# A change to a kernel

A Trainium2 kernel in raw Bass. Each change is traced through the code before it is run; then its result is given, and at the end why.

## The inputs

From the reference program:

~~~python
kernel_name = 'mk_adj_resnorm_d1_adj_r2_fb9445'
_drawn_inputs = setup_inputs
def setup_inputs(seed: int=0):
    np.random.seed(seed)
    _w = jnp.asarray
    def _rec_inputs():
        import jax
        import jax.numpy as jnp
        _gk = jax.random.key(seed)
        x = -9.806e-05 + 1 * jax.random.normal(jax.random.fold_in(_gk, 1), (4096, 64), jnp.float32)
        _w = (1.0 + jnp.arange(4096, dtype=jnp.float32)) ** (-0.5)
        _w = _w / _w.mean()
        _pij = jnp.clip(0.000488281 * _w[:, None] * _w[None, :], 0.0, 1.0)
        _a = jax.random.uniform(jax.random.fold_in(_gk, 2), (4096, 4096)) < _pij
        adj = _a.astype(jnp.int32)
        return (x, adj)
    x, adj = _rec_inputs()
    def _L0_gnn_setup():
        import jax, jax.numpy as jnp
        import numpy as np
        ALPHA = 0.2
        NEG_BIG = -9000000000000000.0
        key = jax.random.key(seed)
        k1, k2, k3, k4, k5 = jax.random.split(key, 5)
        N, M, F_in, F_out = (4096, 4096, 64, 64)
        item_embs = jax.random.normal(k1, (N, F_in), dtype=jnp.float32)
        entity_embs = jax.random.normal(k2, (M, F_in), dtype=jnp.float32)
        adj = jax.random.randint(k3, (N, M), 0, 2, dtype=jnp.int32)
        W = jax.random.normal(k4, (F_in, F_out), dtype=jnp.float32)
        a = jax.random.normal(k5, (2 * F_out, 1), dtype=jnp.float32)
        return {'item_embs': item_embs, 'entity_embs': entity_embs, 'adj': adj, 'W': W, 'a': a}
    _L0_gnn_all = _L0_gnn_setup()
    _L0_gnn_in = {k: v for k, v in _L0_gnn_all.items() if k in ('entity_embs', 'W', 'a')}
    del _L0_gnn_all
    return {'x': x, 'adj': adj, 'L0_gnn_entity_embs': _L0_gnn_in['entity_embs'], 'L0_gnn_W': _L0_gnn_in['W'], 'L0_gnn_a': _L0_gnn_in['a']}
def setup_inputs(seed=0):
    import zlib
    import numpy as np
    out = dict(_drawn_inputs(seed))
    spreads = {}
    factors = {}
    for name, (base, spread) in spreads.items():
        noise = np.random.default_rng([zlib.crc32(name.encode()), seed]).standard_normal(out[name].shape)
        drawn = base * np.exp(spread * noise) if base else spread * noise
        out[name] = jnp.asarray(drawn.astype(out[name].dtype))
    for name, factor in factors.items():
        out[name] = (out[name] * factor).astype(out[name].dtype)
    return out
~~~

## The kernel

This version passes the check below. Parts that the changes do not touch are left out, as marked.

~~~python
import numpy as np
import concourse.bass as bass
from concourse import mybir
from contextlib import ExitStack
P = 128
N, M, F = 4096, 4096, 64
SIZES = (4, 8, 8, 8, 4)
T = max(SIZES)
NG = len(SIZES)
TILE0 = [sum(SIZES[:g]) for g in range(NG)]
NT = N // P
NB = M // P
STEPS = NG * NB
PAIRS = STEPS // 2
GROUP_PAIRS = NB // 2
CHUNK = 4
CHUNKS = STEPS // CHUNK
LATE = NB // CHUNK - 1
RAWS = 5
RING = 44
SLOTS = 5
XS = 4
LAG = 3
TURNED = 4
CODES = 32
SPAN = 128.0
FLOOR = 100.0
LN2 = 0.6931471805599453
Q = 32
QUADS = P // Q
ALPHA = 0.2
CLEAR = 120.0
LEVELS = 84
ONE = 48
EPS = 1e-5
HIST_LAG = 3
HIST_END = 22
ACC_AT = 2
TURN_SUMS_AT = 5
TURN_BACK_AT = 10
ELU_AT = 14
SQUARE_AT = 21
HIST_COPY_AT = 23
SPREAD_AT = 24
DECODE_AT = 27
ROW_AT = 27
DROW_AT = 28
FEATURES_AT = 11
NONE_AT = (27, 29)
RESCALE_AT = 30
NONE = 40
FINISH_AT = {7: 0, 13: 1, 17: 2, 18: 3, 19: 4, 20: 5, 24: 6, 25: 7}
ROWS = N // 512
CODES_AT = 7
def attention_layernorm(nc, x, adj, ent_blocks, turned_in, weights_in, out):
    fp32, bf16, i32 = mybir.dt.float32, mybir.dt.bfloat16, mybir.dt.int32
    fp8, u8, u16, i16 = mybir.dt.float8e3, mybir.dt.uint8, mybir.dt.uint16, mybir.dt.int16
    ALU, ACT, AX = mybir.AluOpType, mybir.ActivationFunctionType, mybir.AxisListType
    def rows(a, g):
        part = a[P * TILE0[g]:P * (TILE0[g] + SIZES[g]), :]
        return part.rearrange("(p t) m -> p t m", p=P)
    ctx = ExitStack()
    with ctx:
        def sb(name, shape, dt):
            return ctx.enter_context(nc.sbuf_tensor(name, shape, dt))
        def ps(name, shape, dt):
            return ctx.enter_context(nc.psum_tensor(name, shape, dt))
        def sem(name):
            return ctx.enter_context(nc.semaphore(name))
        raw = sb("raw", [P, RAWS, T, P * CHUNK], fp8)
        mask = sb("mask", [P, RING // 2, P * T], u16)
        pb = sb("pb", [P, N], fp32)
        ent_sb = sb("ent_sb", [P, NB, F], fp32)
        x_sb = sb("x_sb", [P, NT, F], fp32)
        wts = sb("wts", [P, SLOTS, P * T], fp32)
        xm = sb("xm", [P, XS // 2, P * T], u16)
        drow = sb("drow", [P, 2, P * T], bf16)
        codes = sb("codes", [P, NB, CODES], bf16)
        ident = sb("ident", [P, P], bf16)
        w_sb = sb("w_sb", [F, 2 * F + 2], fp32)
        wa_row = sb("wa_row", [P, 2, F], fp32)
        onesf = sb("onesf", [P, P], fp32)
        identf = sb("identf", [P, P], fp32)
        stack = sb("stack", [P, 2, CODES], fp32)
        steps_k = sb("steps_k", [P, CODES], fp32)
        steps_key = sb("steps_key", [P, CODES], fp32)
        code_bias = sb("code_bias", [P, 1], fp32)
        above = sb("above", [P, T, CODES], fp32)
        acc_sb = sb("acc_sb", [P, P * T // 2], fp32)
        wsum_sb = sb("wsum_sb", [P, 2 * P], fp32)
        qcol = sb("qcol", [P, NB], fp32)
        qneg = sb("qneg", [P, NB], fp32)
        place = sb("place", [P, NB], fp32)
        q_bend = sb("q_bend", [P, NB], fp32)
        q_bias = sb("q_bias", [P, NB], fp32)
        qm = sb("qm", [P, 2], fp32)
        q_two = sb("q_two", [2, 1], fp32)
        q_diag = sb("q_diag", [2, 2], fp32)
        qg = sb("qg", [P, 2], fp32)
        p_top = sb("p_top", [P, 1], fp32)
# ... lines 101 to 120 left out
        p_scale = sb("p_scale", [P, 1], fp32)
# ... lines 122 to 126 left out
        ent_part = sb("ent_part", [P, F], fp32)
# ... lines 128 to 136 left out
        ent_wa2 = wts[:, 0:2, :].rearrange("p s (b f) -> p (s b) f", f=F)
        offs = wts[:, 2, 0:NB * CODES].rearrange("p (b k) -> p b k", k=CODES)
        a_rep = wts[0:F, 4, 0:2 * P].rearrange("f (k m) -> f k m", k=2)
        hist_sb = acc_sb
        pairs = [ps(f"pairs{i}", [P, P * T], bf16) for i in range(TURNED)]
        acc = [ps(f"acc{i}", [P, 512], fp32) for i in range(2)]
        hist = ps("hist", [P, 512], fp32)
        misc = ps("misc", [P, 512], fp32)
        row_ps = misc[:, :].bitcast(bf16)
        w_in = sem("w_in")
        ent_in = sem("ent_in")
        adj_in = [sem(f"adj_in{i}") for i in range(RAWS)]
        late_in = sem("late_in")
        x_in = sem("x_in")
        out_done = sem("out_done")
        ident_done = sem("ident_done")
        iota_done = sem("iota_done")
        stack_done = sem("stack_done")
        const_done = sem("const_done")
        wa_mm = sem("wa_mm")
        wa_done = sem("wa_done")
        rep_done = sem("rep_done")
        qcol_step = sem("qcol_step")
        qm_done = sem("qm_done")
        qm_mm = sem("qm_mm")
        q_two_done = sem("q_two_done")
        q_diag_done = sem("q_diag_done")
        qg_mm = sem("qg_mm")
        qg_done = sem("qg_done")
        q_step = sem("q_step")
        offs_done = sem("offs_done")
        codes_done = sem("codes_done")
        pcol_step = sem("pcol_step")
        p_mm = sem("p_mm")
        p_rows = sem("p_rows")
        p_top_done = sem("p_top_done")
        p_top_mm = sem("p_top_mm")
        p_all_done = sem("p_all_done")
        p_all_mm = sem("p_all_mm")
        shift_step = sem("shift_step")
        bias_done = sem("bias_done")
        part_done = sem("part_done")
        none_done = sem("none_done")
        none_mm = sem("none_mm")
        pair_mm = sem("pair_mm")
# ... lines 182 to 209 left out
        def cols(g):
            return P * SIZES[g]
        def half(g):
            return SIZES[g] // 2
        def fourth(g):
            return -(-SIZES[g] // QUADS)
        def fourths(g):
            return [(k, t, min(fourth(g), SIZES[g] - t)) for k, t in enumerate(range(0, SIZES[g], fourth(g)))]
        def features_at(g, t):
            at = P * (t % half(g)) + F * (t // half(g))
            return slice(at, at + F)
        def none_half(g):
            return e[:, :, :].rearrange("p t f -> p (t f)")[:, 0:P * half(g)]
        def made_by(s):
            if s < 0:
                return GROUP_PAIRS
            first = NB - (RING - NB)
            return min(PAIRS, (s + RING) // 2 if s >= first else GROUP_PAIRS + GROUP_PAIRS * s // first)
        def slot(j):
            return j % (RING // 2)
        def mask_made(engine, j):
            engine.wait_ge(mask_done, j + 1)
        def half_of(pair_tile, dtype, k, at, n):
            return pair_tile[:, at:at + n].bitcast(dtype).rearrange("p (n h) -> p n h", h=2)[:, :, k]
        def load_entities(engine, k):
            src = ent_blocks.rearrange("(p h) (r c) f -> h c p r f", h=2, c=2)
            for c in range(2):
                dst = ent_sb[c * P // 2:(c + 1) * P // 2, :, :].rearrange("p (r h) f -> p r h f", h=2)
                engine.dma_start(dst[:, :, k, :], src[k, c]).then_inc(ent_in, 16)
        @block.sync
        def _(sp):
            sp.dma_start(w_sb[:, :], weights_in).then_inc(w_in, 16)
            load_entities(sp, 0)
            sp.wait_ge(ent_in, 64)
            for g in range(NG):
                sp.dma_start(x_sb[:, TILE0[g]:TILE0[g] + SIZES[g], :], rows(x, g)).then_inc(x_in, 16)
            for g in range(NG):
                if g < NG - 1:
                    sp.wait_ge(y_done, g + 1)
                else:
                    sp.wait_ge(last_done, 1)
                sp.dma_start(rows(out, g), y[:, 0:SIZES[g], :]).then_inc(out_done, 16)
            sp.wait_ge(out_done, 16 * NG)
        @block.gpsimd
        def _(pool):
            def load(n):
                g, c = divmod(n, NB // CHUNK)
                if n >= RAWS:
                    pool.wait_ge(pair_mm, (n - RAWS + 1) * CHUNK // 2)
                first = CHUNK // 2 if n == LATE else CHUNK
                pool.dma_start(raw[:, n % RAWS, 0:SIZES[g], 0:P * first],
                               rows(adj, g)[:, :, P * CHUNK * c:P * (CHUNK * c + first)]).then_inc(adj_in[n % RAWS], 16)
                if n == LATE:
                    pool.dma_start(raw[:, n % RAWS, 0:SIZES[g], P * first:P * CHUNK],
                                   rows(adj, g)[:, :, P * (CHUNK * c + first):P * CHUNK * (c + 1)]).then_inc(late_in, 16)
            def deviation(g):
                n = SIZES[g]
                pool.wait_ge(var_done, g + 1)
                pool.tensor_tensor(rstd[:, 0:n], var[:, 0:n], mhalf[:, 0:n], ALU.pow).then_inc(rstd_done, 1)
            load(0)
            pool.iota(steps_k[:, :], [[1, CODES]], base=0, channel_multiplier=0,
                      allow_small_or_imprecise_dtypes=True).then_inc(iota_done, 1)
            pool.memset(ident[:, :], 0.0).then_inc(ident_done, 1)
            pool.memset(identf[:, :], 0.0).then_inc(ident_done, 1)
            pool.wait_ge(ident_done, 2)
            pool.affine_select(out=identf[:, :], in_=identf[:, :], compare_op=ALU.not_equal, fill=1.0,
                               base=0, pattern=[[-1, P]], channel_multiplier=1).then_inc(ident_done, 1)
            pool.affine_select(out=ident[:, :], in_=ident[:, :], compare_op=ALU.not_equal, fill=1.0,
                               base=0, pattern=[[-1, P]], channel_multiplier=1).then_inc(ident_done, 1)
            for n in range(1, RAWS):
                load(n)
            deviations = 0
            for n in range(RAWS, CHUNKS):
                load(n)
                if n == (NB * (deviations + 1) + 28 + RING) // CHUNK + RAWS - 1:
                    deviation(deviations)
                    deviations += 1
            for g in range(deviations, NG):
                deviation(g)
        @block.scalar
        def _(act):
            load_entities(act, 1)
            act.wait_ge(const_done, 2)
            act.activation(rstd[:, :], mhalf[:, :], ACT.Exp)
            def p_row(c):
                act.wait_ge(p_mm, c + 1)
                if c == 0:
                    act.wait_ge(bias_done, 3)
                act.activation(pb[:, 512 * c:512 * c + 512], acc[c % 2][:, :], ACT.Copy, scale=p_scale[:, :]).then_inc(p_rows, 1)
            def store_pair(j):
                i = 2 * j
                act.wait_ge(pair_mm, j + 1)
                if i >= RING:
                    act.wait_ge(x_done, (i - RING) // 2 + 1)
                n = cols(i // NB)
                act.copy(mask[:, slot(j), 0:n].bitcast(i32), pairs[j % TURNED][:, 0:n].bitcast(i32)).then_inc(mask_done, 1)
            def copy_hist(g):
                n = P * half(g)
                act.wait_ge(hist_mm, GROUP_PAIRS * (g + 1))
                if g >= 2:
                    act.wait_ge(turn_back_mm, g - 1)
                act.activation(hist_sb[:, 0:n], hist[:, 0:n], ACT.Copy).then_inc(hist_copied, 1)
            def weights(g, b):
                i = NB * g + b
                part = wts[:, i % SLOTS, 0:cols(g)]
                act.wait_ge(z_done, i + 1)
                act.activation(part, part, ACT.Exp, bias=q_bias[:, b:b + 1], scale=unit[:, :]).then_inc(w_done, 1)
            def elu(g):
                n = SIZES[g]
                act.wait_ge(att_done, g + 1)
                act.activation(e[:, 0:n, :], y[:, 0:n, :], ACT.Exp).then_inc(elu_done, 1)
            def features(g):
                act.wait_ge(turn_back_mm, g + 1)
                act.wait_ge(sums_taken, g + 1)
                if g:
                    act.wait_ge(out_done, 16 * g)
                for t in range(SIZES[g]):
                    ins = act.activation(y[:, t, :], misc[:, features_at(g, t)], ACT.Copy, scale=total[:, t:t + 1])
                ins.then_inc(feats_taken, 1)
            def rescale(g):
                act.wait_ge(rstd_done, g + 1)
                for t in range(SIZES[g]):
                    ins = act.activation(y[:, t, :], y[:, t, :], ACT.Copy, scale=rstd[:, t:t + 1])
                ins.then_inc(y_done, 1)
            def none_rows(g, k):
                n = P * half(g)
                if k:
                    act.wait_ge(none_mm, 2 * g + 1)
                elif g:
                    act.wait_ge(var_done, g)
                act.activation(none_half(g), drow[:, g % 2, n * k:n * k + n], ACT.Relu, scale=2.0 ** (1 - NONE),
                               bias=minus_one[:, :]).then_inc(none_done, 1)
            def squares(g):
                n = SIZES[g]
                act.wait_ge(centred, g + 1)
                act.activation(e[:, 0:n, :], y[:, 0:n, :], ACT.Square).then_inc(square_done, 1)
            def take_row(g):
                act.wait_ge(row_mm, g + 1)
                if g >= 2:
                    act.wait_ge(x_done, GROUP_PAIRS * (g - 1))
                act.activation(drow[:, g % 2, 0:cols(g)], row_ps[:, 0:cols(g)], ACT.Copy).then_inc(drow_done, 1)
            def take_acc(g):
                act.wait_ge(w_used, NB * (g + 1))
                if g:
                    act.wait_ge(turn_back_mm, g)
                act.wait_ge(spread_mm, min(g + 2, NG))
                rows_of_sums = Q * len(fourths(g))
                features_taken = act.activation(acc_sb[:, 0:P * half(g)], acc[0][:, 0:P * half(g)], ACT.Copy)
                if g + 1 < NG:
                    act.activation(wsum_sb[0:rows_of_sums, 0:P * fourth(g)], acc[1][0:rows_of_sums, 0:P * fourth(g)],
                                   ACT.Copy).then_inc(acc_free, 1)
                else:
                    features_taken.then_inc(acc_free, 1)
            for j in range(GROUP_PAIRS):
                store_pair(j)
                if j == CODES_AT:
                    act.wait_ge(offs_done, 2)
                    act.activation(codes[:, :, :], offs, ACT.Exp, bias=code_bias[:, :], scale=SPAN * LN2).then_inc(codes_done, 1)
                if j == GROUP_PAIRS - 2:
                    p_row(0)
            copy_hist(0)
            for c in range(1, ROWS):
                p_row(c)
            act.wait_ge(bias_done, 3)
            for g in range(NG):
                for b in range(NB):
                    s = NB * g + b
                    if g and b == ACC_AT:
                        take_acc(g - 1)
                    if g + 1 < NG and b == DROW_AT:
                        take_row(g + 1)
                    for j in range(made_by(s - 1), made_by(s)):
# ... lines 382 to 399 left out
        def _(dve):
# ... lines 401 to 404 left out
            dve.memset(share[:, :], M / P).then_inc(const_done, 1)
            dve.wait_ge(const_done, 1)
            dve.wait_ge(w_in, 16)
            dve.tensor_tensor(a_rep[:, :, :], onesf[0:F, :].unsqueeze(1).to_broadcast([F, 2, P]),
                              w_sb[:, 2 * F:2 * F + 2].unsqueeze(2).to_broadcast([F, 2, P]), ALU.mult).then_inc(rep_done, 1)
            dve.wait_ge(wa_mm, 1)
            dve.tensor_copy(wa_row[:, :, :], acc[0][:, 0:2 * F].rearrange("p (k f) -> p k f", f=F)).then_inc(wa_done, 1)
            dve.wait_ge(wa_done, 1)
            def q_columns():
                dve.wait_ge(ent_in, 64)
                dve.tensor_tensor(ent_wa2[:, :, :], ent_sb[:, :, :], wa_row[:, 1, :].unsqueeze(1).to_broadcast([P, NB, F]),
                                  ALU.mult).then_inc(qcol_step, 1)
                dve.wait_ge(qcol_step, 1)
                dve.tensor_reduce(qcol[:, :], ent_wa2[:, :, :], AX.X, ALU.add).then_inc(qcol_step, 1)
                dve.wait_ge(qcol_step, 2)
                dve.tensor_reduce(qm[:, 0:1], qcol[:, :], AX.X, ALU.max).then_inc(qm_done, 1)
                dve.tensor_scalar(qneg[:, :], qcol[:, :], -1.0, None, ALU.mult).then_inc(qcol_step, 1)
                dve.wait_ge(qcol_step, 3)
                dve.tensor_reduce(qm[:, 1:2], qneg[:, :], AX.X, ALU.max).then_inc(qm_done, 1)
            def q_scale():
                dve.wait_ge(qm_mm, 1)
                dve.tensor_reduce(q_two[:, :], misc[0:2, 0:P], AX.X, ALU.max).then_inc(q_two_done, 1)
                dve.wait_ge(q_two_done, 1)
                dve.wait_ge(ident_done, 3)
                dve.tensor_scalar(q_diag[:, :], identf[0:2, 0:2], q_two[:, :], None, ALU.mult).then_inc(q_diag_done, 1)
                dve.wait_ge(qg_mm, 1)
                dve.tensor_copy(qg[:, :], misc[:, P:P + 2]).then_inc(qg_done, 1)
                dve.wait_ge(qg_done, 1)
                dve.tensor_tensor(qabs[:, :], qg[:, 0:1], qg[:, 1:2], ALU.max)
                dve.tensor_tensor(qrange[:, :], qg[:, 0:1], qg[:, 1:2], ALU.add).then_inc(q_step, 1)
                dve.wait_ge(q_step, 1)
                dve.tensor_scalar(margin[:, :], qrange[:, :], 0.01, 1e-6, ALU.mult, ALU.add).then_inc(q_step, 1)
                dve.wait_ge(q_step, 2)
                dve.scalar_tensor_tensor(margin[:, :], qabs[:, :], 1e-4, margin[:, :], ALU.mult, ALU.add).then_inc(q_step, 1)
                dve.wait_ge(q_step, 3)
                dve.tensor_tensor(qmin_neg[:, :], qg[:, 1:2], margin[:, :], ALU.add)
                dve.scalar_tensor_tensor(qrange[:, :], margin[:, :], 2.0, qrange[:, :], ALU.mult, ALU.add).then_inc(q_step, 1)
                dve.wait_ge(q_step, 4)
                dve.tensor_scalar(qstep[:, :], qrange[:, :], 1.0 / (CODES * SPAN), None, ALU.mult)
                dve.tensor_scalar(qrange[:, :], qrange[:, :], 1.0 / CODES, None, ALU.mult).then_inc(q_step, 1)
                dve.wait_ge(q_step, 5)
                dve.reciprocal(qinv[:, :], qrange[:, :])
                dve.scalar_tensor_tensor(qbase[:, :], qstep[:, :], FLOOR - 127.0, qmin_neg[:, :], ALU.mult,
                                         ALU.subtract).then_inc(q_step, 1)
                dve.wait_ge(q_step, 6)
                dve.tensor_scalar(key_slope[:, 0:1], qstep[:, :], -1.0, None, ALU.mult)
                dve.tensor_scalar(key_slope[:, 1:2], qstep[:, :], -ALPHA, None, ALU.mult)
                dve.tensor_scalar(place[:, :], qcol[:, :], qmin_neg[:, :], qinv[:, :], ALU.add, ALU.mult).then_inc(q_step, 1)
                dve.wait_ge(q_step, 7)
                dve.wait_ge(iota_done, 1)
                dve.tensor_tensor(offs, place[:, :].unsqueeze(2).to_broadcast([P, NB, CODES]),
                                  steps_k[:, :].unsqueeze(1).to_broadcast([P, NB, CODES]), ALU.subtract).then_inc(offs_done, 1)
                dve.wait_ge(offs_done, 1)
                dve.tensor_scalar(offs, offs, 1.0, None, ALU.min).then_inc(offs_done, 1)
                dve.tensor_scalar(steps_key[:, :], steps_k[:, :], SPAN, None, ALU.mult)
                for c in range(2):
                    dve.tensor_tensor(stack[:, c, :], identf[:, 2 * Q * c:2 * Q * c + Q], identf[:, 2 * Q * c + Q:2 * Q * c + 2 * Q],
                                      ALU.add).then_inc(stack_done, 1)
            def p_columns():
                dve.wait_ge(x_in, 16 * NG)
                dve.tensor_tensor(x_wa1[:, :, :], x_sb[:, :, :], wa_row[:, 0, :].unsqueeze(1).to_broadcast([P, NT, F]),
                                  ALU.mult).then_inc(pcol_step, 1)
                dve.wait_ge(pcol_step, 1)
                dve.tensor_reduce(pcol[:, :], x_wa1[:, :, :], AX.X, ALU.add).then_inc(pcol_step, 1)
                dve.wait_ge(pcol_step, 2)
                dve.tensor_reduce(p_top[:, :], pcol[:, :], AX.X, ALU.max).then_inc(p_top_done, 1)
            def p_highest():
                dve.wait_ge(p_top_mm, 1)
                dve.tensor_reduce(p_all[0:1, :], misc[0:1, 320:320 + P], AX.X, ALU.max).then_inc(p_all_done, 1)
            def find_shift():
                dve.wait_ge(p_all_mm, 1)
                dve.tensor_scalar(reach[:, :], misc[:, 448:449], qg[:, 0:1], 0.0, ALU.add, ALU.max).then_inc(shift_step, 1)
                dve.tensor_scalar(shift[:, :], qg[:, 0:1], ALPHA, CLEAR, ALU.mult, ALU.add).then_inc(shift_step, 1)
                dve.wait_ge(shift_step, 2)
                dve.scalar_tensor_tensor(shift[:, :], reach[:, :], 1 - ALPHA, shift[:, :], ALU.mult, ALU.add).then_inc(shift_step, 1)
                dve.wait_ge(shift_step, 3)
                dve.tensor_scalar(q_bias[:, :], qcol[:, :], shift[:, :], None, ALU.subtract).then_inc(bias_done, 1)
                dve.tensor_tensor(base_diff[:, :], shift[:, :], qbase[:, :], ALU.subtract).then_inc(shift_step, 1)
                dve.scalar_tensor_tensor(key_base[:, :], qbase[:, :], -ALPHA, shift[:, :], ALU.mult, ALU.add).then_inc(shift_step, 1)
                dve.scalar_tensor_tensor(span[:, :], qmin_neg[:, :], ALPHA, shift[:, :], ALU.mult, ALU.add).then_inc(shift_step, 1)
                dve.wait_ge(shift_step, 5)
                dve.tensor_scalar(p_base[:, :], pcol[:, :], ALPHA - 1, base_diff[:, :], ALU.mult, ALU.add).then_inc(shift_step, 1)
                dve.wait_ge(shift_step, 7)
                dve.reciprocal(span_inv[:, :], span[:, :]).then_inc(shift_step, 1)
                dve.tensor_scalar(unit[:, :], span[:, :], 1.0 / (3 * LEVELS), None, ALU.mult).then_inc(bias_done, 1)
                dve.wait_ge(shift_step, 8)
                dve.tensor_scalar(p_scale[:, :], span_inv[:, :], (1 - ALPHA) * 3 * LEVELS, None, ALU.mult).then_inc(bias_done, 1)
                dve.tensor_scalar(q_scaled[:, :], span_inv[:, :], (ALPHA - 1) * 3 * LEVELS, None, ALU.mult).then_inc(shift_step, 1)
                dve.tensor_scalar(level_of[:, :], span_inv[:, :], float(LEVELS), None, ALU.mult).then_inc(shift_step, 1)
                dve.wait_ge(shift_step, 9)
                dve.tensor_scalar(q_bend[:, :], qcol[:, :], q_scaled[:, :], None, ALU.mult).then_inc(shift_step, 1)
            def decode(g):
                m = SIZES[g]
                s = slice(TILE0[g], TILE0[g] + m)
                n = 8 * g
                found = misc[:, 0:CODES * m].rearrange("p (t k) -> p t k", k=CODES)
                key_of = lambda a: a[:, 0:m, :]
                dve.wait_ge(spread_mm, g + 1)
                dve.scalar_tensor_tensor(key_of(above), found, 0.0, steps_key[:, :].unsqueeze(1).to_broadcast([P, m, CODES]),
                                         ALU.is_gt, ALU.mult).then_inc(st_step, 1)
                dve.wait_ge(st_step, n + 1)
                dve.scalar_tensor_tensor(key_of(above), found.bitcast(i32), 2.0 ** -23, key_of(above), ALU.mult,
                                         ALU.add).then_inc(st_step, 1)
                dve.wait_ge(st_step, n + 2)
                dve.tensor_reduce(st[:, 3, 0:m].rearrange("p (c r) -> p r c", c=2),
                                  key_of(above).rearrange("p (r c) k -> p r c k", c=2), AX.X, ALU.max).then_inc(st_step, 1)
                dve.wait_ge(st_step, n + 3)
                if g == 0:
                    dve.wait_ge(shift_step, 11)
                dve.scalar_tensor_tensor(st[:, 0, 0:m], st[:, 3, 0:m], key_slope[:, 0:1], p_base[:, s], ALU.mult,
                                         ALU.add).then_inc(st_step, 1)
                dve.tensor_scalar(st[:, 1, 0:m], st[:, 3, 0:m], key_slope[:, 1:2], key_base[:, :], ALU.mult,
                                  ALU.add).then_inc(st_step, 1)
                dve.tensor_scalar(empty[:, s], st[:, 3, 0:m], 1.0, 2.0 ** NONE, ALU.is_le, ALU.mult).then_inc(st_step, 1)
                dve.wait_ge(st_step, n + 6)
                dve.tensor_tensor(st[:, 2, 0:m], st[:, 0, 0:m], st[:, 1, 0:m], ALU.min).then_inc(st_step, 1)
                dve.wait_ge(st_step, n + 7)
                dve.tensor_scalar(level[:, 0:m], st[:, 2, 0:m], level_of[:, :], LEVELS + 1.0, ALU.mult, ALU.min).then_inc(st_step, 1)
                dve.wait_ge(st_step, n + 8)
                if g:
                    dve.wait_ge(row_mm, g)
                dve.scalar_tensor_tensor(dcol[:, 0:m], level[:, 0:m], 3.0 / ONE, empty[:, s], ALU.mult,
                                         ALU.max).then_inc(d_done, 1)
            def take_row(g):
                dve.wait_ge(row_mm, g + 1)
                dve.tensor_copy(drow[:, g % 2, 0:cols(g)], row_ps[:, 0:cols(g)]).then_inc(drow_done, 1)
            def masked(j):
                i = 2 * j
                g, n = i // NB, cols(i // NB)
                mask_made(dve, j)
                dve.wait_ge(drow_done, g + 1)
                if i >= XS:
                    dve.wait_ge(z_done, i - XS + 2)
                dve.tensor_tensor(xm[:, j % (XS // 2), 0:n], mask[:, slot(j), 0:n], drow[:, g % 2, 0:n], ALU.mult).then_inc(x_done, 1)
            def exponents(g, b):
                i, n = NB * g + b, cols(g)
                if i >= SLOTS:
                    dve.wait_ge(w_used, i - SLOTS + 1)
                dve.wait_ge(x_done, i // 2 + 1)
                dve.scalar_tensor_tensor(wts[:, i % SLOTS, 0:n], pb[:, P * TILE0[g]:P * TILE0[g] + n], q_bend[:, b:b + 1],
                                         half_of(xm[:, i // 2 % (XS // 2), :], u8, b % 2, 0, n), ALU.max, ALU.add).then_inc(z_done, 1)
            fin = [0]
            def fin_wait():
                dve.wait_ge(fin_step, fin[0])
            def fin_inc(ins):
                fin[0] += 1
                ins.then_inc(fin_step, 1)
            def totals(g, sums):
                k, c, n = len(fourths(g)), fourth(g), SIZES[g]
                order = lambda a: a.rearrange("p (k c) -> p k c", c=c)
                dve.wait_ge(turn_sums_mm, g + 1)
                dve.reciprocal(order(total[:, 0:n]), sums[:, 0:QUADS * c].rearrange("p (c k) -> p k c", k=QUADS)[:, 0:k, :]
                               ).then_inc(sums_taken, 1)
            def finish(g, part):
                n = SIZES[g]
                y_g, e_g, x_gr = y[:, 0:n, :], e[:, 0:n, :], x_sb[:, TILE0[g]:TILE0[g] + n, :]
                spread = lambda a: a[:, 0:n].unsqueeze(2).to_broadcast([P, n, F])
                if part == 0:
                    totals(g, misc if g + 1 < NG else hist)
                elif part == 1:
                    dve.wait_ge(feats_taken, g + 1)
                    dve.tensor_tensor(y_g, y_g, x_gr, ALU.add).then_inc(att_done, 1)
                elif part == 2:
                    dve.wait_ge(att_done, g + 1)
                    dve.wait_ge(elu_done, g + 1)
                    fin_inc(dve.scalar_tensor_tensor(y_g, y_g, 0.0, x_gr, ALU.max, ALU.add))
                elif part == 3:
                    fin_wait()
                    fin_inc(dve.scalar_tensor_tensor(y_g, e_g, 1.0, y_g, ALU.min, ALU.add))
                elif part == 4:
                    fin_wait()
                    fin_inc(dve.tensor_reduce(mean[:, 0:n], y_g, AX.X, ALU.add))
                elif part == 5:
                    fin_wait()
                    dve.scalar_tensor_tensor(y_g, spread(mean), -1.0 / F, y_g, ALU.mult, ALU.add).then_inc(centred, 1)
                elif part == 6:
                    dve.wait_ge(square_done, g + 1)
                    fin_inc(dve.tensor_reduce(var[:, 0:n], e_g, AX.X, ALU.add))
                elif part == 7:
                    fin_wait()
                    dve.tensor_scalar(var[:, 0:n], var[:, 0:n], 1.0 / F, EPS, ALU.mult, ALU.add).then_inc(var_done, 1)
                else:
                    dve.wait_ge(centred, g + 1)
                    dve.wait_ge(rstd_done, g + 1)
                    dve.tensor_tensor(y_g, y_g, spread(rstd), ALU.mult).then_inc(last_done, 1)
            def finish_last():
                g = NG - 1
                n, sums = SIZES[g], Q * len(fourths(g))
                y_g, e_g, x_gr = y[:, 0:n, :], e[:, 0:n, :], x_sb[:, TILE0[g]:TILE0[g] + n, :]
                pos = wts[:, 0, 0:n * F].rearrange("p (t f) -> p t f", f=F)
                dve.wait_ge(w_used, STEPS)
                dve.wait_ge(turn_sums_mm, g)
                dve.tensor_copy(wsum_sb[0:sums, 0:P * fourth(g)], acc[1][0:sums, 0:P * fourth(g)]).then_inc(last_wsum, 1)
                for part in (0, 1):
                    finish(g, part)
                dve.wait_ge(att_done, NG)
                fin_inc(dve.scalar_tensor_tensor(pos, y_g, 0.0, x_gr, ALU.max, ALU.add))
                fin_wait()
                dve.wait_ge(elu_done, NG)
                fin_inc(dve.scalar_tensor_tensor(y_g, e_g, 1.0, pos, ALU.min, ALU.add))
                for part in (4, 5):
                    finish(g, part)
                dve.wait_ge(centred, NG)
                dve.tensor_tensor(e_g, y_g, y_g, ALU.mult).then_inc(square_done, 1)
                for part in (6, 7, 8):
                    finish(g, part)
            def entity_part(k):
                f = slice(0, Q) if k == 0 else slice(Q, F)
                dve.tensor_reduce(ent_part[:, f], ent_sb[:, :, f].rearrange("p b f -> p f b"), AX.X, ALU.add).then_inc(part_done, 1)
            q_columns()
            q_scale()
            p_columns()
            p_highest()
            find_shift()
            for k in range(2):
                entity_part(k)
            decode(0)
            take_row(0)
            masked(0)
            dve.wait_ge(p_rows, 1)
            for g in range(NG):
                for b in range(NB):
                    s = NB * g + b
                    if g and b in FINISH_AT:
                        finish(g - 1, FINISH_AT[b])
                    if g + 1 < NG and b == DECODE_AT:
                        decode(g + 1)
                    exponents(g, b)
                    if s == 2:
                        dve.wait_ge(p_rows, ROWS)
                    if b % 2 == 0 and s + 2 < STEPS:
                        masked(s // 2 + 1)
            finish_last()
        @block.tensor
        def _(pe):
            pe.wait_ge(w_in, 16)
            pe.wait_ge(rep_done, 1)
            for k in range(2):
                ins = pe.matmul(acc[0][:, F * k:F * k + F], a_rep[:, k, :], w_sb[:, 0:F], start=True, stop=True)
            ins.then_inc(wa_mm, 1)
            def q_highest():
                pe.wait_ge(qm_done, 2)
                pe.wait_ge(ident_done, 3)
                pe.matmul(misc[0:2, 0:P], qm[:, :], identf[:, :], start=True, stop=True).then_inc(qm_mm, 1)
            def q_to_all():
                pe.wait_ge(q_diag_done, 1)
                pe.matmul(misc[:, P:P + 2], onesf[0:2, :], q_diag[:, :], start=True, stop=True).then_inc(qg_mm, 1)
            def p_row(c):
                pe.wait_ge(pcol_step, 2)
                if c >= 2:
                    pe.wait_ge(p_rows, c - 1)
                for t in range(4):
                    ins = pe.transpose(acc[c % 2][:, P * t:P * t + P], pcol[:, 4 * c + t:4 * c + t + 1].to_broadcast([P, P]), identf[:, :])
                ins.then_inc(p_mm, 1)
            def p_highest():
                pe.wait_ge(p_top_done, 1)
                pe.matmul(misc[0:1, 320:320 + P], p_top[:, :], identf[:, :], start=True, stop=True).then_inc(p_top_mm, 1)
            def p_to_all():
                pe.wait_ge(p_all_done, 1)
                pe.matmul(misc[:, 448:449], onesf[0:1, :], p_all[0:1, :], start=True, stop=True).then_inc(p_all_mm, 1)
            def turn_pair(j):
                n = 2 * j // CHUNK
                pe.wait_ge(adj_in[n % RAWS], 16 * (n // RAWS + 1))
                if j == GROUP_PAIRS - 1:
                    pe.wait_ge(late_in, 16)
                if j >= TURNED:
                    mask_made(pe, j - TURNED)
                i = 2 * j
                at = P * (i % CHUNK)
                for t in range(SIZES[i // NB]):
                    ins = pe.transpose(pairs[j % TURNED][:, P * t:P * t + P], raw[:, n % RAWS, t, at:at + 2 * P].bitcast(bf16), ident[:, :])
                ins.then_inc(pair_mm, 1)
            def add_hist(j):
                g, pair = divmod(j, GROUP_PAIRS)
# ... lines 679 to 684 left out
                for k in range(2):
                    i = 2 * j + k
                    for c in range(2):
                        to = Q * (2 * c + k)
                        ins = pe.matmul(hist[to:to + Q, 0:n], codes[:, i % NB, :], half_of(mask[:, slot(j), :], fp8, k, n * c, n),
                                        start=(pair == 0), stop=(pair == GROUP_PAIRS - 1))
                ins.then_inc(hist_mm, 1)
            def spread_hist(g):
                pe.wait_ge(hist_copied, g + 1)
                pe.wait_ge(stack_done, 2)
                if g == 0:
                    pe.wait_ge(shift_step, 3)
                if g >= 2:
                    pe.wait_ge(feats_taken, g - 1)
                for r in range(half(g)):
                    ins = pe.matmul(misc[:, 2 * CODES * r:2 * CODES * r + 2 * CODES], hist_sb[:, P * r:P * r + P],
                                    stack[:, :, :].rearrange("p c k -> p (c k)"), start=True, stop=True)
                ins.then_inc(spread_mm, 1)
            def make_row(g):
                pe.wait_ge(d_done, g + 1)
                for t in range(SIZES[g]):
                    ins = pe.transpose(row_ps[:, P * t:P * t + P], dcol[:, t:t + 1].to_broadcast([P, P]), ident[:, :])
                ins.then_inc(row_mm, 1)
            def weigh(g, b):
                i = NB * g + b
                pe.wait_ge(w_done, i + 1)
                if i == 0:
                    pe.wait_ge(p_rows, ROWS)
                if b == 0 and g:
                    pe.wait_ge(acc_free, g)
                part = wts[:, i % SLOTS, :]
                n = P * half(g)
                for k in range(2):
                    for f in range(2):
                        to = F * k + Q * f
                        pe.matmul(acc[0][to:to + Q, 0:n], ent_sb[:, b, Q * f:Q * f + Q], part[:, n * k:n * k + n],
                                  start=(b == 0), stop=(b == NB - 1))
                for k, t, m in fourths(g):
                    ins = pe.matmul(acc[1][Q * k:Q * k + Q, 0:P * m], onesf[:, 0:Q], part[:, P * t:P * t + P * m],
                                    start=(b == 0), stop=(b == NB - 1))
                ins.then_inc(w_used, 1)
            def add_none(g, k):
                n = P * half(g)
                pe.wait_ge(none_done, 2 * g + k + 1)
                if g == 0:
                    pe.wait_ge(part_done, 2)
                for f in range(2):
                    to = F * k + Q * f
                    pe.matmul(acc[0][to:to + Q, 0:n], ent_part[:, Q * f:Q * f + Q], none_half(g), start=False, stop=False)
                for q, t, m in fourths(g):
                    if t // half(g) == k:
                        at = P * (t - half(g) * k)
                        ins = pe.matmul(acc[1][Q * q:Q * q + Q, 0:P * m], share[:, :], none_half(g)[:, at:at + P * m],
                                        start=False, stop=False)
                ins.then_inc(none_mm, 1)
            def turn_sums(g):
                k = len(fourths(g))
# ... lines 742 to 749 left out
                for c in range(fourth(g)):
                    ins = pe.matmul(to[:, QUADS * c:QUADS * c + k], wsum_sb[0:Q * k, P * c:P * c + P],
                                    identf[0:Q * k, 0:Q * k:Q], start=True, stop=True)
                ins.then_inc(turn_sums_mm, 1)
            def turn_back(g):
                if g + 1 < NG:
                    pe.wait_ge(sums_taken, g + 1)
                else:
                    pe.wait_ge(acc_free, NG)
                    pe.wait_ge(drow_done, NG)
                for t in range(half(g)):
                    ins = pe.transpose(misc[:, P * t:P * t + P], acc_sb[:, P * t:P * t + P], identf[:, :])
                ins.then_inc(turn_back_mm, 1)
            hists = [0]
            def hist_to(pair):
                while hists[0] < pair:
                    add_hist(hists[0])
                    hists[0] += 1
            pe.wait_ge(ident_done, 4)
            for j in range(GROUP_PAIRS):
                turn_pair(j)
                if j == 1:
                    q_highest()
                    q_to_all()
                if j == 12:
                    p_highest()
                if j == 13:
                    p_to_all()
                    p_row(0)
                hist_to(min(j - 1, 3 * (j - 9)))
            hist_to(GROUP_PAIRS)
            p_row(1)
            spread_hist(0)
            for c in range(2, 5):
                p_row(c)
            make_row(0)
            for c in range(5, ROWS):
                p_row(c)
            for g in range(NG):
                for b in range(NB):
                    s = NB * g + b
                    if g and b == LAG - 1:
                        weigh(g - 1, NB - 1)
                    for j in range(made_by(s - 1), made_by(s)):
                        turn_pair(j)
                    hist_to(min(made_by(s), GROUP_PAIRS * (g + 2)) if b == HIST_END else made_by(s - HIST_LAG))
# ... lines 796 to 811 left out
def kernel(x, adj, L0_gnn_entity_embs, L0_gnn_W, L0_gnn_a):
# ... lines 813 to 818 left out
    ent_blocks = ent.reshape(NB, P, F).transpose(1, 0, 2)
# ... lines 820 to 824 left out
    args = {k: nc.dram_tensor(f"{k}_dram", v.shape, mybir.dt.from_np(v.dtype), kind="ExternalInput").ap()
            for k, v in arrays.items()}
    out = nc.dram_tensor("out_dram", (N, F), mybir.dt.float32, kind="ExternalOutput").ap()
# ... lines 828 to 831 left out
~~~

## The check

Each version is built for the chip and then run in the instruction-level simulator with its race detector on. The run must end, and the outputs must be finite and agree with the reference within bounds. A version can fail by a data race, a semaphore race, a deadlock, NaN or inf, wrong values, a read of memory that it has not written, or a refusal by the build. The simulator fills memory that was never written with NaN and refuses most reads of bytes that still belong to an earlier tile.

## Change 1, to the kernel above

~~~diff
--- before.py
+++ after.py
@@ -16,7 +16,7 @@
 CHUNK = 4
 CHUNKS = STEPS // CHUNK
 LATE = NB // CHUNK - 1
-RAWS = 5
+RAWS = 8
 RING = 44
 SLOTS = 5
 XS = 4
@@ -52,6 +52,9 @@
 FINISH_AT = {7: 0, 13: 1, 17: 2, 18: 3, 19: 4, 20: 5, 24: 6, 25: 7}
 ROWS = N // 512
 CODES_AT = 7
+PART_AT = (8, 12)
+ENT_AFTER = 5
+ROWS_EARLY = (1, 2, 3)
 def attention_layernorm(nc, x, adj, ent_blocks, turned_in, weights_in, out):
     fp32, bf16, i32 = mybir.dt.float32, mybir.dt.bfloat16, mybir.dt.int32
     fp8, u8, u16, i16 = mybir.dt.float8e3, mybir.dt.uint8, mybir.dt.uint16, mybir.dt.int16
@@ -71,6 +74,7 @@
         mask = sb("mask", [P, RING // 2, P * T], u16)
         pb = sb("pb", [P, N], fp32)
         ent_sb = sb("ent_sb", [P, NB, F], fp32)
+        ent_nat = sb("ent_nat", [P, NB, F], fp32)
         x_sb = sb("x_sb", [P, NT, F], fp32)
         wts = sb("wts", [P, SLOTS, P * T], fp32)
         xm = sb("xm", [P, XS // 2, P * T], u16)
@@ -88,6 +92,7 @@
         above = sb("above", [P, T, CODES], fp32)
         acc_sb = sb("acc_sb", [P, P * T // 2], fp32)
         wsum_sb = sb("wsum_sb", [P, 2 * P], fp32)
+        q_nat = sb("q_nat", [P, NB], fp32)
         qcol = sb("qcol", [P, NB], fp32)
         qneg = sb("qneg", [P, NB], fp32)
         place = sb("place", [P, NB], fp32)
@@ -144,6 +149,7 @@
         misc = ps("misc", [P, 512], fp32)
         row_ps = misc[:, :].bitcast(bf16)
         w_in = sem("w_in")
+        nat_in = sem("nat_in")
         ent_in = sem("ent_in")
         adj_in = [sem(f"adj_in{i}") for i in range(RAWS)]
         late_in = sem("late_in")
@@ -158,6 +164,8 @@
         rep_done = sem("rep_done")
         qcol_step = sem("qcol_step")
         qm_done = sem("qm_done")
+        q_order_mm = sem("q_order_mm")
+        q_ordered = sem("q_ordered")
         qm_mm = sem("qm_mm")
         q_two_done = sem("q_two_done")
         q_diag_done = sem("q_diag_done")
@@ -169,6 +177,7 @@
         pcol_step = sem("pcol_step")
         p_mm = sem("p_mm")
         p_rows = sem("p_rows")
+        p_rows_early = sem("p_rows_early")
         p_top_done = sem("p_top_done")
         p_top_mm = sem("p_top_mm")
         p_all_done = sem("p_all_done")
@@ -224,7 +233,7 @@
             if s < 0:
                 return GROUP_PAIRS
             first = NB - (RING - NB)
-            return min(PAIRS, (s + RING) // 2 if s >= first else GROUP_PAIRS + GROUP_PAIRS * s // first)
+            return min(PAIRS, (s + RING) // 4 * 2 if s >= first else (GROUP_PAIRS + GROUP_PAIRS * s // first) // 2 * 2)
         def slot(j):
             return j % (RING // 2)
         def mask_made(engine, j):
@@ -239,10 +248,12 @@
         @block.sync
         def _(sp):
             sp.dma_start(w_sb[:, :], weights_in).then_inc(w_in, 16)
-            load_entities(sp, 0)
-            sp.wait_ge(ent_in, 64)
+            sp.dma_start(ent_nat[:, :, :], ent_blocks).then_inc(nat_in, 16)
             for g in range(NG):
                 sp.dma_start(x_sb[:, TILE0[g]:TILE0[g] + SIZES[g], :], rows(x, g)).then_inc(x_in, 16)
+            sp.wait_ge(adj_in[ENT_AFTER], 16)
+            for k in range(2):
+                load_entities(sp, k)
             for g in range(NG):
                 if g < NG - 1:
                     sp.wait_ge(y_done, g + 1)
@@ -288,7 +299,6 @@
                 deviation(g)
         @block.scalar
         def _(act):
-            load_entities(act, 1)
             act.wait_ge(const_done, 2)
             act.activation(rstd[:, :], mhalf[:, :], ACT.Exp)
             def p_row(c):
@@ -369,7 +379,8 @@
                     p_row(0)
             copy_hist(0)
             for c in range(1, ROWS):
-                p_row(c)
+                if c not in ROWS_EARLY:
+                    p_row(c)
             act.wait_ge(bias_done, 3)
             for g in range(NG):
                 for b in range(NB):
@@ -411,14 +422,14 @@
             dve.tensor_copy(wa_row[:, :, :], acc[0][:, 0:2 * F].rearrange("p (k f) -> p k f", f=F)).then_inc(wa_done, 1)
             dve.wait_ge(wa_done, 1)
             def q_columns():
-                dve.wait_ge(ent_in, 64)
-                dve.tensor_tensor(ent_wa2[:, :, :], ent_sb[:, :, :], wa_row[:, 1, :].unsqueeze(1).to_broadcast([P, NB, F]),
+                dve.wait_ge(nat_in, 16)
+                dve.tensor_tensor(ent_wa2[:, :, :], ent_nat[:, :, :], wa_row[:, 1, :].unsqueeze(1).to_broadcast([P, NB, F]),
                                   ALU.mult).then_inc(qcol_step, 1)
                 dve.wait_ge(qcol_step, 1)
-                dve.tensor_reduce(qcol[:, :], ent_wa2[:, :, :], AX.X, ALU.add).then_inc(qcol_step, 1)
+                dve.tensor_reduce(q_nat[:, :], ent_wa2[:, :, :], AX.X, ALU.add).then_inc(qcol_step, 1)
                 dve.wait_ge(qcol_step, 2)
-                dve.tensor_reduce(qm[:, 0:1], qcol[:, :], AX.X, ALU.max).then_inc(qm_done, 1)
-                dve.tensor_scalar(qneg[:, :], qcol[:, :], -1.0, None, ALU.mult).then_inc(qcol_step, 1)
+                dve.tensor_reduce(qm[:, 0:1], q_nat[:, :], AX.X, ALU.max).then_inc(qm_done, 1)
+                dve.tensor_scalar(qneg[:, :], q_nat[:, :], -1.0, None, ALU.mult).then_inc(qcol_step, 1)
                 dve.wait_ge(qcol_step, 3)
                 dve.tensor_reduce(qm[:, 1:2], qneg[:, :], AX.X, ALU.max).then_inc(qm_done, 1)
             def q_scale():
@@ -427,6 +438,9 @@
                 dve.wait_ge(q_two_done, 1)
                 dve.wait_ge(ident_done, 3)
                 dve.tensor_scalar(q_diag[:, :], identf[0:2, 0:2], q_two[:, :], None, ALU.mult).then_inc(q_diag_done, 1)
+                dve.wait_ge(q_order_mm, 1)
+                dve.tensor_copy(qcol[:, :].rearrange("p (r h) -> p h r", h=2),
+                                misc[:, 256:256 + NB].rearrange("p (h r) -> p h r", h=2)).then_inc(q_ordered, 1)
                 dve.wait_ge(qg_mm, 1)
                 dve.tensor_copy(qg[:, :], misc[:, P:P + 2]).then_inc(qg_done, 1)
                 dve.wait_ge(qg_done, 1)
@@ -447,6 +461,7 @@
                 dve.scalar_tensor_tensor(qbase[:, :], qstep[:, :], FLOOR - 127.0, qmin_neg[:, :], ALU.mult,
                                          ALU.subtract).then_inc(q_step, 1)
                 dve.wait_ge(q_step, 6)
+                dve.wait_ge(q_ordered, 1)
                 dve.tensor_scalar(key_slope[:, 0:1], qstep[:, :], -1.0, None, ALU.mult)
                 dve.tensor_scalar(key_slope[:, 1:2], qstep[:, :], -ALPHA, None, ALU.mult)
                 dve.tensor_scalar(place[:, :], qcol[:, :], qmin_neg[:, :], qinv[:, :], ALU.add, ALU.mult).then_inc(q_step, 1)
@@ -608,16 +623,22 @@
                 dve.tensor_tensor(e_g, y_g, y_g, ALU.mult).then_inc(square_done, 1)
                 for part in (6, 7, 8):
                     finish(g, part)
+            def p_row(c):
+                dve.wait_ge(p_mm, c + 1)
+                if c == ROWS_EARLY[0]:
+                    dve.wait_ge(bias_done, 3)
+                dve.tensor_scalar(pb[:, 512 * c:512 * c + 512], acc[c % 2][:, :], p_scale[:, :], None,
+                                  ALU.mult).then_inc(p_rows_early, 1)
             def entity_part(k):
                 f = slice(0, Q) if k == 0 else slice(Q, F)
-                dve.tensor_reduce(ent_part[:, f], ent_sb[:, :, f].rearrange("p b f -> p f b"), AX.X, ALU.add).then_inc(part_done, 1)
+                dve.tensor_reduce(ent_part[:, f], ent_nat[:, :, f].rearrange("p b f -> p f b"), AX.X, ALU.add).then_inc(part_done, 1)
             q_columns()
             q_scale()
             p_columns()
             p_highest()
             find_shift()
-            for k in range(2):
-                entity_part(k)
+            for c in ROWS_EARLY:
+                p_row(c)
             decode(0)
             take_row(0)
             masked(0)
@@ -630,8 +651,10 @@
                     if g + 1 < NG and b == DECODE_AT:
                         decode(g + 1)
                     exponents(g, b)
+                    if g == 0 and b in PART_AT:
+                        entity_part(PART_AT.index(b))
                     if s == 2:
-                        dve.wait_ge(p_rows, ROWS)
+                        dve.wait_ge(p_rows, ROWS - len(ROWS_EARLY))
                     if b % 2 == 0 and s + 2 < STEPS:
                         masked(s // 2 + 1)
             finish_last()
@@ -646,13 +669,21 @@
                 pe.wait_ge(qm_done, 2)
                 pe.wait_ge(ident_done, 3)
                 pe.matmul(misc[0:2, 0:P], qm[:, :], identf[:, :], start=True, stop=True).then_inc(qm_mm, 1)
+            def q_order():
+                for h in range(2):
+                    for c in range(2):
+                        ins = pe.matmul(misc[c * P // 2:(c + 1) * P // 2, 256 + 16 * h:256 + 16 * h + 16], identf[:, h::2],
+                                        q_nat[:, c::2], start=True, stop=True)
+                ins.then_inc(q_order_mm, 1)
             def q_to_all():
                 pe.wait_ge(q_diag_done, 1)
                 pe.matmul(misc[:, P:P + 2], onesf[0:2, :], q_diag[:, :], start=True, stop=True).then_inc(qg_mm, 1)
             def p_row(c):
                 pe.wait_ge(pcol_step, 2)
-                if c >= 2:
-                    pe.wait_ge(p_rows, c - 1)
+                if c - 2 in ROWS_EARLY:
+                    pe.wait_ge(p_rows_early, ROWS_EARLY.index(c - 2) + 1)
+                elif c >= 2:
+                    pe.wait_ge(p_rows, 1 + max(0, c - 2 - ROWS_EARLY[-1]))
                 for t in range(4):
                     ins = pe.transpose(acc[c % 2][:, P * t:P * t + P], pcol[:, 4 * c + t:4 * c + t + 1].to_broadcast([P, P]), identf[:, :])
                 ins.then_inc(p_mm, 1)
@@ -709,7 +740,8 @@
                 i = NB * g + b
                 pe.wait_ge(w_done, i + 1)
                 if i == 0:
-                    pe.wait_ge(p_rows, ROWS)
+                    pe.wait_ge(p_rows, ROWS - len(ROWS_EARLY))
+                    pe.wait_ge(ent_in, 64)
                 if b == 0 and g:
                     pe.wait_ge(acc_free, g)
                 part = wts[:, i % SLOTS, :]
@@ -768,22 +800,26 @@
             pe.wait_ge(ident_done, 4)
             for j in range(GROUP_PAIRS):
                 turn_pair(j)
-                if j == 1:
+                if j == 3:
                     q_highest()
+                    q_order()
                     q_to_all()
-                if j == 12:
+                if j == 11:
                     p_highest()
                 if j == 13:
                     p_to_all()
-                    p_row(0)
+                    for c in range(2):
+                        p_row(c)
+                if j == GROUP_PAIRS - 1:
+                    for c in range(2, 4):
+                        p_row(c)
                 hist_to(min(j - 1, 3 * (j - 9)))
             hist_to(GROUP_PAIRS)
-            p_row(1)
+            p_row(4)
             spread_hist(0)
-            for c in range(2, 5):
-                p_row(c)
+            p_row(5)
             make_row(0)
-            for c in range(5, ROWS):
+            for c in range(6, ROWS):
                 p_row(c)
             for g in range(NG):
                 for b in range(NB):
~~~

### Trace

1. The diff in order, without judgement.
- RAWS 5 to 8: `raw`, the `adj_in` list, Pool's load waits and the `deviation` trigger.
- New PART_AT, ENT_AFTER, ROWS_EARLY.
- New SBUF `ent_nat` [P,32,64] fp32 and `q_nat` [P,32].
- New semaphores nat_in, q_order_mm, q_ordered, p_rows_early.
- `made_by` rounds down to even.
- SP loads ent_nat, then x, then waits for adj_in[5] and issues all four entity DMAs. ACT loses its two.
- ACT skips rows 1, 2, 3. DVE takes them into `pb`.
- `q_columns` works from ent_nat and q_nat. `q_scale` copies misc columns 256:288 into qcol.
- `entity_part` reads ent_nat and moves to b = 8, 12.
- PE gains `q_order` (misc), new p_row waits, an ent_in wait in `weigh`, and moved calls.

2. Space. raw grows from 20480 to 32768 B and ent_nat adds 8192. The printed large tensors: 32768 + 45056 (mask) + 16384 (pb) + 3·8192 + 20480 (wts) + 8192 (xm, drow) come to about 147456 B, and the small ones add roughly 15 KB. That is far below 208 KiB. PSUM stays at 4+2+1+1 = 8 banks.

3. Does RAWS = 8 break the late half? LATE = 7 goes to slot 7. `load(7)` falls in the loop `for n in range(1, RAWS)`, and pair 15 waits `late_in`. load(8) waits pair_mm (8-8+1)·2 = 2, which frees chunk 0. load(39) waits 64. Each reuse follows the pairs of its old chunk.

4. Does the deviation schedule deadlock? The first trigger is n = (32+28+44)//4+7 = 33, after a wait for pair_mm 52. `made_by(60)` = 104//4·2 = 52, so PE reaches that at s = 60, before ACT's rescale at s = 62. The next trigger would be 41, above the last n = 39, so deviation(1) runs after the loop. Its last load waits pair_mm 64, reached at s = 84, before rescale(1) at s = 94. Chunk 34 is first needed at s = 96, while var_done 1 comes at s = 57. No cycle.

5. `made_by`: s=0 gives 16, s=19 gives 31 rounded to 30, s=20 gives 32, s=22 gives 66//4·2 = 32, s=24 gives 34. At b = 22 of group g it gives 16g+32, exactly GROUP_PAIRS·(g+2), so the histogram closes before HIST_COPY_AT. Its last pair waits x_done 16g+10, supplied by `masked` at b = 16. s=116 gives 80, all pairs. The ring is asked for no more than before.

6. Early rows. PE row 2 waits p_rows 1 (ACT row 0). Rows 3, 4, 5 wait p_rows_early 1, 2, 3. Row 6 waits p_rows 2 (ACT row 4), and row 7 waits 3 (row 5). Each is the previous reader of that acc bank. ACT row 0 runs after store_pair(14), and PE's row 2 comes after turn_pair(15), so nothing circles. DVE's first early row waits bias_done 3 for p_scale. ACT's total is 5 = ROWS - 3. DVE's own pb rows 1 to 3 reach its group 1 reads through early 3, PE row 5, ACT, and `dve.wait_ge(p_rows, ROWS - len(ROWS_EARLY))` at s = 2.

7. Entities. ent_sb[64c+p, 2r+h] = ent_blocks[2p+h, 2r+c]. `q_order` selects k = 2m+h by `identf[:, h::2]` and columns `c::2`, so misc[64c+m, 256+16h+r] = q_nat[2m+h, 2r+c]. The copy puts h, r into 2r+h. The order agrees. `ent_part` is summed over partitions against a row equal on all of them, so natural order gives the same total. `weigh` waits ent_in 64 before its first ent_sb read. DVE has nat_in before ent_nat, and part_done 2 arrives by b = 12, before NONE_AT 27.

8. SP's wait `adj_in[ENT_AFTER], 16`: chunk 13 adds to the same semaphore only after pair_mm 12, whose turns waited for chunk 5's full 16. Increments of chunk 13 cannot satisfy the wait early.

9. Neighbours of `q_order` on PE. The sequence is now
`pe.matmul(misc[0:2, 0:P], ...).then_inc(qm_mm, 1)`, then four matmuls into misc[64c:64c+64, 256+16h:...], then `pe.wait_ge(q_diag_done, 1)`. No wait stands between the first matmul and those four. On DVE, `dve.wait_ge(qm_mm, 1)` is followed by `dve.tensor_reduce(q_two[:, :], misc[0:2, 0:P], ...)`. Is any order given between that read and the q_order writes? q_two_done is awaited only by DVE, and PE's next wait, q_diag_done, comes after q_order. None.

10. Do they share a bank and quadrant? misc is [P,512] fp32, one 2 KiB bank. The read touches partitions 0-1; the c = 0 matmuls write partitions 0-63, quadrant 0 included. Bytes differ (columns 0:128 against 256:288), but the Trainium skill's PSUM page states that a TensorE write and a VectorE read in one bank and quadrant collide even at disjoint columns, and that guarding must go by bank and quadrant.

11. A second place. DVE issues q_diag with q_diag_done, then waits q_order_mm and copies `misc[:, 256:256 + NB]`. PE's q_to_all waits only q_diag_done 1 and writes `misc[:, P:P + 2]` on all 128 partitions. Its q_order has already finished, so the copy and this matmul start on nearly the same event. q_ordered is awaited only on DVE. Same bank, all quadrants, unordered.

12. Is the old code disciplined by bank here? spread_hist(0) writes misc columns 0:128, yet waits `shift_step, 3`, which follows the reads of misc[:, 448:449]. ACT's features waits sums_taken although both sides only read misc. The old q_highest and q_to_all were separated by q_diag_done, which follows the reduce. The two new places lack such a wait. Start flags on misc clear bits but no data, so values are not lost by them.

13. Remaining: the strided stationary identf is ordinary SBUF fp32, and outputs start at partitions 0 and 64, which are legal. Lines of add_hist, turn_sums, add_none and kernel are left out and do not bear on step 9.

14. Weighing: schedules, counts, values and space close. The misc bank is written by PE while DVE may read it, first between q_order and the q_two reduce, then between q_to_all and the qcol copy. Both are unordered on every schedule by construction. The forecast is a PSUM bank conflict, with some chance that only byte overlaps are reported.

Verdict before the run: it fails with a data race (chance of passing: 22 in 100).

### Result

The version failed with a data race.

~~~text
PsumBankConflict: PSUM bank conflict (core 0): DVE READ(misc) and the earlier PE WRITE(misc) both use PSUM bank 7, partitions 0-31, and nothing orders them: the earlier instruction is PE instruction #22 and engine DVE is only synchronized with PE instructions through #19.
Prior Instruction I-1993 :  PE Matmult out=[dt.float32@misc_set+272:[[512, 64], [1, 16]]] in=[dt.float32@q_nat_set:[[32, 128], [2, 16]], dt.float32@identf_set+1:[[128, 128], [2, 64]]] start_tensor_calc=True stop_tensor_calc=True tile_size=(128, 64) tile_position=(0, 0) 
Current Instruction I-911 : DVE TensorReduce wait:S[qm_mm]>=1 out=[dt.float32@q_two_set:[[1, 2], [1, 1]]] in=[dt.float32@misc_set:[[512, 2], [1, 128]]] op=AluOpType.max axis=AxisListType.X  update:S[q_two_done]++1
~~~

## Trying a fix

Steps 9 and 10 found this: PE #22, a `q_order` matmul at misc column 272, is unordered with the DVE reduce awaiting `qm_mm`, which synchronizes only through PE #19. PE needs `q_two_done` before `q_order`; step 11's twin needs `q_ordered` before `q_to_all`.

~~~diff
--- before.py
+++ after.py
@@ -671,4 +671,5 @@
                 pe.matmul(misc[0:2, 0:P], qm[:, :], identf[:, :], start=True, stop=True).then_inc(qm_mm, 1)
             def q_order():
+                pe.wait_ge(q_two_done, 1)
                 for h in range(2):
                     for c in range(2):
@@ -678,4 +679,5 @@
             def q_to_all():
                 pe.wait_ge(q_diag_done, 1)
+                pe.wait_ge(q_ordered, 1)
                 pe.matmul(misc[:, P:P + 2], onesf[0:2, :], q_diag[:, :], start=True, stop=True).then_inc(qg_mm, 1)
             def p_row(c):
~~~

Each PE write to `misc` now follows completion of the DVE read before it: the reduce, then the copy into `qcol`. DVE issues that copy before waiting for `qg_mm`, and `q_order_mm` needs only `q_two_done`, so the waits form no circle. No count or space changes. `p_highest` already follows through `p_top_done`. The remaining risk is a second fault hidden behind the first, in the early rows or the left-out lines; a pass is the likelier outcome. Chance of passing: 83 in 100.

The patched version passed the check.

The run confirms that the two waits pass the check, not on a chip. Both places are cured in one patch; the message bears out the first, while the second hunk was not tested alone. Given up: `q_order` running behind `q_highest` beside the reduce, and `q_to_all` beside the copy.

## Why change 1 failed

The rule that decides is the Trainium skill's, on its PSUM page: guard by bank and quadrant, not by address; all of `misc` is one bank. Before the change PE's next `misc` write stood behind `q_diag_done`, which follows the reduce. A chip would be harmed if the accesses overlap in time: that page reports a hardware error and mostly wrong data for the reader.

The trace in hindsight. The forecast of the trace was right, and the conflict came at the first of its two places. Step 12 overstates its example of `features`: "both sides only read misc" holds for g = 0 to 3, while for g = 4 `totals` gets `hist`. Nor does that wait show guarding by bank: `features` reads `total`, which the instruction that raises `sums_taken` writes. Step 6 is wrong to put row 3 among group 1's reads: group 1 reads columns 512 to 1535 of `pb`, which are rows 1 and 2, and row 3 is first read by group 2. Step 13 is wrong to list `add_none` among the left-out lines: it is printed whole. Of the recounted figures, 52 and 64 for the loads, 16g+32 for the histogram, 5 for `p_rows` and 147456 B hold. Step 2's "roughly 15 KB" is a guess resting partly on left-out declarations. Step 11's second fault was real by the code but not reported; the patched version orders it by `q_ordered`. The result settles the doubt whether only byte overlaps are reported.

To carry over. When a matmul is issued behind one that signals a reader on another engine, check whether it writes the same PSUM bank and 32-partition quadrant that this reader is about to read, even in other columns. A wait on the earlier matmul does not order the later one.
